# Slot schedule of the early negative-max transposes and the order of their stores to DRAM

A Trainium2 kernel in raw Bass, reviewed for correctness before it was run.

## The reference

~~~python
import numpy as np
import jax
import jax.numpy as jnp
def _softmax(x, axis=-1):
    return jax.nn.softmax(x, axis=axis)
def _gelu(x):
    return jax.nn.gelu(x, approximate=True)
def _silu(x):
    return jax.nn.silu(x)
def _sigmoid(x):
    return jax.nn.sigmoid(x)
def _layernorm(x, axis=-1, eps=1e-05):
    m = jnp.mean(x, axis=axis, keepdims=True)
    v = jnp.var(x, axis=axis, keepdims=True)
    return (x - m) / jnp.sqrt(v + eps)
def _scatter_add(tgt, idx, src, axis=0):
    return tgt.at[idx].add(src)
def _segment_sum(src, seg, n):
    return jax.ops.segment_sum(src, seg, n)
kernel_name = 'mk_recurrent_d1_jaxref_r8_89405d'
def setup_inputs(seed: int=0):
    np.random.seed(seed)
    _w = jnp.asarray
    def _L0_attn_setup():
        import jax, jax.numpy as jnp
        import numpy as np
        D = 128
        H = 16
        DH = D // H
        key = jax.random.key(seed)
        ks = jax.random.split(key, 7)
        s = 0.02
        return {'z': jax.random.normal(ks[0], (8, 128, D), dtype=jnp.float32), 'ln_w': jnp.ones((D,), dtype=jnp.float32), 'ln_b': jnp.zeros((D,), dtype=jnp.float32), 'W_qkv': jax.random.normal(ks[1], (D, 3 * D), dtype=jnp.float32) * s, 'b_qkv': jnp.zeros((3 * D,), dtype=jnp.float32), 'W_proj': jax.random.normal(ks[2], (D, D), dtype=jnp.float32) * s, 'b_proj': jnp.zeros((D,), dtype=jnp.float32)}
    _L0_attn_in = _L0_attn_setup()
    def _L0_ffn_setup():
        import jax, jax.numpy as jnp
        import numpy as np
        from jax import lax
        D = 128
        H = 512
        E = 8
        TOPK = 2
        key = jax.random.key(seed)
        ks = jax.random.split(key, 7)
        s = 0.02
        return {'x': jax.random.normal(ks[0], (2, 256, D), dtype=jnp.float32), 'W1': jax.random.normal(ks[1], (E, D, H), dtype=jnp.float32) * s, 'b1': jnp.zeros((E, H), dtype=jnp.float32), 'W2': jax.random.normal(ks[2], (E, H, D), dtype=jnp.float32) * s, 'b2': jnp.zeros((E, D), dtype=jnp.float32), 'Wr': jax.random.normal(ks[3], (D, E), dtype=jnp.float32) * s, 'br': jnp.zeros((E,), dtype=jnp.float32)}
    _L0_ffn_in = _L0_ffn_setup()
    _d = {'L0_attn_z': _L0_attn_in['z'], 'L0_attn_ln_w': _L0_attn_in['ln_w'], 'L0_attn_ln_b': _L0_attn_in['ln_b'], 'L0_attn_W_qkv': _L0_attn_in['W_qkv'], 'L0_attn_b_qkv': _L0_attn_in['b_qkv'], 'L0_attn_W_proj': _L0_attn_in['W_proj'], 'L0_attn_b_proj': _L0_attn_in['b_proj'], 'L0_ffn_W1': _L0_ffn_in['W1'], 'L0_ffn_b1': _L0_ffn_in['b1'], 'L0_ffn_W2': _L0_ffn_in['W2'], 'L0_ffn_b2': _L0_ffn_in['b2'], 'L0_ffn_Wr': _L0_ffn_in['Wr'], 'L0_ffn_br': _L0_ffn_in['br']}
    _x0 = _d['L0_attn_z']
    _d['L0_attn_z'] = jax.random.normal(jax.random.fold_in(jax.random.key(seed), 1), (4, 1024, 128), dtype=_x0.dtype)
    del _x0
    return _d
def reference(L0_attn_z, L0_attn_ln_w, L0_attn_ln_b, L0_attn_W_qkv, L0_attn_b_qkv, L0_attn_W_proj, L0_attn_b_proj, L0_ffn_W1, L0_ffn_b1, L0_ffn_W2, L0_ffn_b2, L0_ffn_Wr, L0_ffn_br):
    def _L0_attn_ref(z, ln_w, ln_b, W_qkv, b_qkv, W_proj, b_proj):
        import jax, jax.numpy as jnp
        import numpy as np
        D = 128
        H = 16
        DH = D // H
        b, n, d = z.shape
        mu = jnp.mean(z, axis=-1, keepdims=True)
        var = jnp.var(z, axis=-1, keepdims=True)
        zn = (z - mu) / jnp.sqrt(var + 1e-05) * ln_w + ln_b
        qkv = (zn @ W_qkv + b_qkv).reshape(b, n, 3, H, DH)
        q = qkv[:, :, 0].transpose(0, 2, 1, 3)
        k = qkv[:, :, 1].transpose(0, 2, 1, 3)
        v = qkv[:, :, 2].transpose(0, 2, 1, 3)
        scale = 1.0 / jnp.sqrt(jnp.asarray(DH, dtype=z.dtype))
        scores = jnp.einsum('bhqd,bhkd->bhqk', q, k) * scale
        attn = jax.nn.softmax(scores, axis=-1)
        msa = jnp.einsum('bhqk,bhkd->bhqd', attn, v)
        msa_cat = msa.transpose(0, 2, 1, 3).reshape(b, n, d)
        out = msa_cat @ W_proj + b_proj
        return z + out
    def _L0_ffn_ref(x, W1, b1, W2, b2, Wr, br):
        import jax, jax.numpy as jnp
        import numpy as np
        from jax import lax
        D = 128
        H = 512
        E = 8
        TOPK = 2
        B, S, _ = x.shape
        xf = x.reshape(-1, D)
        logits = xf @ Wr + br
        topv, _ = lax.top_k(logits, TOPK)
        thresh = topv[:, TOPK - 1:TOPK]
        masked = jnp.where(logits >= thresh, logits, -jnp.inf)
        weights = jax.nn.softmax(masked, axis=-1)
        h = jax.nn.gelu(jnp.einsum('td,edh->eth', xf, W1) + b1[:, None, :], approximate=False)
        expert_out = jnp.einsum('eth,ehd->etd', h, W2) + b2[:, None, :]
        out = jnp.einsum('etd,te->td', expert_out, weights)
        return out.reshape(B, S, D)
    x = L0_attn_z
    xn = _layernorm(x, axis=-1)
    s = _L0_attn_ref(xn, L0_attn_ln_w, L0_attn_ln_b, L0_attn_W_qkv, L0_attn_b_qkv, L0_attn_W_proj, L0_attn_b_proj)
    g = _silu(_L0_ffn_ref(xn, L0_ffn_W1, L0_ffn_b1, L0_ffn_W2, L0_ffn_b2, L0_ffn_Wr, L0_ffn_br))
    x = x + s * g
    return x
_drawn_inputs = setup_inputs
def setup_inputs(seed=0):
    import zlib
    import numpy as np
    out = dict(_drawn_inputs(seed))
    spreads = {'L0_attn_ln_w': (1.0, 0.6),
     'L0_attn_ln_b': (0.0, 0.8),
     'L0_attn_b_qkv': (0.0, 0.8),
     'L0_attn_b_proj': (0.0, 0.8),
     'L0_ffn_b1': (0.0, 0.8),
     'L0_ffn_b2': (0.0, 0.1),
     'L0_ffn_br': (0.0, 0.1)}
    factors = {'L0_attn_W_qkv': 8.0, 'L0_attn_W_proj': 8.0, 'L0_ffn_W1': 2.961, 'L0_ffn_W2': 2.671}
    for name, (base, spread) in spreads.items():
        noise = np.random.default_rng([zlib.crc32(name.encode()), seed]).standard_normal(out[name].shape)
        drawn = base * np.exp(spread * noise) if base else spread * noise
        out[name] = jnp.asarray(drawn.astype(out[name].dtype))
    for name, factor in factors.items():
        out[name] = (out[name] * factor).astype(out[name].dtype)
    return out
~~~

## The kernel before

This version failed with a data race:

~~~text
PsumBankConflict: PSUM bank conflict (core 0): Activation READ(psum) and the earlier PE WRITE(psum) both use PSUM bank 5, partitions 0-31, and nothing orders them: the earlier instruction is PE instruction #1447 and engine Activation is only synchronized with PE instructions through #1443. Two engines may not access one 2048-byte PSUM bank within the same 32-partition quadrant at the same time, reads included and whether or not their bytes overlap (here partitions 0-47 on PE and 0-127 on Activation): the bank is one single-ported RAM per partition and the hardware does not arbitrate. On trn2 the NEFF runs to completion and NRT reports TRAINIUM_NC_ERROR_TYPE_PSUM_COLLISION (NRT_EXEC_COMPLETED_WITH_ERR, code 1004), a colliding read can return corrupted data and a colliding Activation or DVE write is mostly dropped; measured for every pairing of a PE write, an Activation read or write and a DVE read or write in one block, clean across quadrants and across banks. Order the two with a semaphore wait, or put them on different banks. (neuron-cc's scheduler fences such pairs, in a pass concourse does not run; Tile serializes the accesses to each PSUM bank.)
[cut]
~~~

Parts that the change does not touch are left out, as marked.

~~~python
from contextlib import ExitStack
import concourse.bass as bass
from concourse import mybir
ALU = mybir.AluOpType
ACT = mybir.ActivationFunctionType
AX = mybir.AxisListType
F32 = mybir.dt.float32
F32R = mybir.dt.float32r
BF16 = mybir.dt.bfloat16
I32 = mybir.dt.int32
P = 128
TG = 512
TT = TG // P
PARTS = 3
SLOTS = 6
Q_PARTS = (0, 1, 2, 0, 1, 0)
K_PARTS = (0, 1, 0, 1, 0, 2)
HALF = 64
VC = 32
EPS = 1e-5
RSQRT_GUESS = 0x5F3759DF
NEWTON = 3
class Chain:
    def __init__(self, eng, sem):
        self.eng, self.sem, self.n = eng, sem, 0
    def mark(self, ins):
        self.n += 1
        ins.then_inc(self.sem, 1)
    def sync(self):
        self.eng.wait_ge(self.sem, self.n)
    def end(self):
        self.sync()
        self.eng.sem_inc(self.sem, -self.n)
        self.n = 0
def run_slots(slots, *plans):
    for s in slots:
        for plan, shift in plans:
            for step in plan.get(s + shift, []):
                step()
def attention_and_experts(nc, x, ln_w, ln_b, w_qkv, b_qkv, w_proj, b_proj, w1, b1, w2, b2, w_r, b_r, out):
    B, N, D = x.shape
    E, _, HID = w1.shape
    H = 16
    DH = D // H
    SCALE = float(DH) ** -0.5
    NG = B * N // TG
    HC = HID // P
    HT = E * HC
    KT = N // P
    NT = N // P
    RAW = 8
    LAG = 8
    PAIRS = B * H // 2
    PB = H // 2
    QROWS = DH * SLOTS
    SROWS = QROWS + PARTS
    VR = DH + 1
    PR = 4
    MXR = 3
    SC = HID // P - 1
    HS = E * SC
    HR = 4
    FR = 3
    WBR = 4
    NM = 2 * PARTS * NT
    assert D == P and N % TG == 0 and N // TG == 2 and HID % P == 0 and SROWS <= HALF
    x_g = x.rearrange("b (g t p) d -> (b g) p t d", p=P, t=TT)
    out_g = out.rearrange("b (g t p) d -> (b g) p t d", p=P, t=TT)
    q_dram = nc.dram_tensor("q_rows_dram", (B, D, SLOTS, N), BF16, kind="Internal").ap()
    k_dram = nc.dram_tensor("k_rows_dram", (B, D, SLOTS, N), BF16, kind="Internal").ap()
    w_dram = nc.dram_tensor("expert_w_dram", (NG, TT, E, P), F32, kind="Internal").ap()
    m_dram = nc.dram_tensor("neg_max_dram", (PAIRS, NM, P), BF16, kind="Internal").ap()
    with ExitStack() as ctx:
        def sb(name, shape, dt=F32, c=ctx):
            return c.enter_context(nc.sbuf_tensor(name, shape, dt))
        def sem(name):
            return ctx.enter_context(nc.semaphore(name))
        xh = sb("xn_t_hi", [P, NG, TG], F32R)
        xl = sb("xn_t_lo", [P, NG, TG], F32R)
        ffn = sb("ffn_t", [P, NG, TG])
        v_sb = sb("v_sb", [P, B * KT, H, VR])
        q_s = sb("q_stack", [P, 2, N], BF16)
        k_s = sb("k_stack", [P, 2, N], BF16)
        q_m = sb("q_max_stack", [P, 2, N], BF16)
        k_m = sb("k_max_stack", [P, 2, N], BF16)
        ident = sb("ident", [P, P])
        ident_b = sb("ident_b", [P, P], BF16)
        cols = sb("cols", [P, 64])
        mx = sb("neg_max_half", [P, MXR, 2, 2 * NT])
        nm = sb("neg_max_rest", [P, 2, 2, NT])
        nmp = sb("neg_max_parts", [P, 2, 2, PARTS, NT], BF16)
        nmT = sb("neg_max_t", [NM, 2, P], BF16)
        ffn_ctx = ExitStack()
        fs = lambda name, shape, dt=F32: sb(name, shape, dt, ffn_ctx)
        w1h = fs("w1_hi", [P, E, HID], F32R)
        w1l = fs("w1_lo", [P, E, HID], F32R)
        w2h = fs("w2_hi", [P, E, SC * D], F32R)
        w2l = fs("w2_lo", [P, E, SC * D], F32R)
        w2f = fs("w2_full", [P, E, D])
        wbc = fs("expert_w_bc", [P, WBR, TG])
        hh = fs("h_hi", [P, HR, TG], F32R)
        hl = fs("h_lo", [P, HR, TG], F32R)
        h32 = fs("h_split", [P, FR, TG])
        hf = fs("h_full", [P, 2, TG])
        prod = fs("prod", [P, 2, TG])
        acc = fs("acc", [P, TG])
        xz = fs("xz", [P, TT, D])
        xnT = fs("xn_t", [P, TG])
        znT = fs("zn_t", [P, TG])
        qkf = fs("qk_full", [P, 2, TG])
        qkp = fs("qk_parts", [P, 2, PARTS, TG], BF16)
        wqkv_sb = fs("wqkv_sb", [P, 3 * D])
        wr_sb = fs("wr_sb", [P, E])
        bv_bc = fs("bv_bc", [P, D])
        br_bc = fs("br_bc", [P, E])
        st1 = fs("bn_parts", [P, TT, 6])
        mv = fs("mean_var", [P, TT, 2])
        nwt = fs("newton", [P, 5, TT])
        guess = fs("guess", [P, TT], I32)
        lg = fs("logits", [P, TT, E])
        top = fs("top8", [P, TT, 8])
        rt = fs("router", [P, 6, TT, E])
        rs = fs("router_sum", [P, 2, TT])
        wT = fs("w_t", [TT * E, P])
        rows = acc[0:48, 0:P]
        ffn_ctx.close()
        w_raw = ffn
        att_ctx = ExitStack()
        ats = lambda name, shape, dt=F32: sb(name, shape, dt, att_ctx)
        p_sb = ats("p_ring", [P, PR, 2, 2, TG])
        wp_sb = ats("wp_sb", [P, D])
        o_sb = ats("o_sb", [P, 2, TG])
        rden = ats("rden", [P, 2, 2, 2, TT])
        msa = ats("msa", [P, B * NT, D])
        msaT = ats("msa_t", [P, 2, TG])
        y = ats("y", [P, NG, TG])
        x_out = ats("x_out", [P, NG, TT, D])
        att_ctx.close()
        psum = ctx.enter_context(nc.psum_tensor("psum", [P, 8 * TG], F32))
        bank = [psum[:, i * TG:(i + 1) * TG] for i in range(8)]
        b5, b6, b7 = bank[5], bank[4], bank[7]
        scores_bank = [psum[:, 2 * i * TG:(2 * i + 2) * TG] for i in range(2)]
        o_bank = bank[4]
        ring = [bank[5], bank[6], bank[7]]
        early_bank = psum[:, 6 * TG:8 * TG].rearrange("p (b k) -> p b k", b=2)
        MAXES = [(p, t, c) for p in range(PAIRS) for t in range(NT) for c in range(2)]
        EARLY = 8 * 2 * NT
        EARLY_PAIRS = EARLY // (2 * NT)
        BLOCKS = PAIRS * KT
        O_TURN = 5
        MAX_BLOCKS = BLOCKS - 2 * KT
        RING = []
        ring_at = {}
        def max_upto(n):
            return min(len(MAXES), EARLY + -(-(n * (len(MAXES) - EARLY)) // MAX_BLOCKS))
        def done_block(p):
            return next(n for n in range(BLOCKS) if max_upto(n + 1) >= (p + 1) * 2 * NT)
        min_at = {done_block(p) + 1: p for p in range(EARLY_PAIRS, PAIRS)}
        turn_at = {done_block(p) + 2: p for p in range(EARLY_PAIRS, PAIRS)}
        def on_ring(item):
            ring_at[item] = len(RING)
            RING.append(item)
        def block_items(n):
            p, kt = divmod(n, KT)
            maxes = [("max", m, hh) for m in range(max_upto(n), max_upto(n + 1)) for hh in range(2)]
            turns = []
            if n in turn_at:
                turns.append(("mT", turn_at[n]))
            if kt == O_TURN and p > 0:
                turns.append(("oT", p - 1))
            return maxes, turns
        for n in range(BLOCKS):
            maxes, turns = block_items(n)
            for item in maxes[:2] + turns + maxes[2:]:
                on_ring(item)
        TAIL = BLOCKS - KT + O_TURN + 1
        EARLY_AT = [HT + 4 + (27 * m) // 16 for m in range(EARLY)]
        EARLY_DONE = [EARLY_AT[(p + 1) * 2 * NT - 1] for p in range(EARLY_PAIRS)]
        EARLY_TURN = [2 * HT + 2, 2 * HT + 28, 3 * HT + 26, 4 * HT + 26, 5 * HT + 26, 6 * HT + 10, 7 * HT + 5, 8 * HT + 1]
        EARLY_MIN = [d + 2 for d in EARLY_DONE]
        def ring_bank(item):
            return ring[ring_at[item] % len(ring)]
        def ring_free(eng, item):
            at = ring_at[item] - len(ring)
            if at < 0:
                return
            kind, k = RING[at][:2]
            if kind == "max":
                eng.wait_ge(S("R"), EARLY + 2 * (k - EARLY) + RING[at][2] + 1)
            elif kind == "mT":
                eng.wait_ge(S("mTc"), k + 1)
            else:
                eng.wait_ge(S("od"), k + 1)
        def maxes_of(p):
            m = (p + 1) * 2 * NT
            return m if m <= EARLY else EARLY + 2 * (m - EARLY)
        C_B1, C_B2 = 0, HT
        C_LNW, C_LNB, C_BQ, C_BK, C_BP = (HT + E + i for i in range(5))
        NROW = HT + E + 5
        BESIDE = NG - NG // B
        POOL_GATES = range(2 * BESIDE // 3)
        DVE_GATES = [g for g in range(NG) if g not in POOL_GATES]
        def col(i):
            return cols[:, i:i + 1]
        sems = {}
        def S(name):
            if name not in sems:
                sems[name] = sem("s_" + name)
            return sems[name]
        s_wbc = [sem(f"s_wbc{e}") for e in range(E)]
        def wait(eng, name, it, per, k):
            if isinstance(it, int):
                if it * per + k > 0:
                    eng.wait_ge(S(name), it * per + k)
            else:
                eng.wait_ge(S(name), it * per + k)
        def weights_lo(eng, n):
            e, slot = n // 2, n % RAW
            hi, lo = ((w1h, w1l), (w2h, w2l))[n % 2]
            eng.wait_ge(S("w_hi"), n + 1)
            w = HID if n % 2 == 0 else SC * D
            eng.tensor_tensor(lo[:, e, :], w_raw[:, slot, 0:w], hi[:, e, :].bitcast(F32), ALU.subtract)\
                .then_inc(S("w_lo_v" if n < RAW else "w_lo_p"), 1)
        def G(t, g):
            return t[:, g, :] if isinstance(g, int) else t[:, bass.ds(g, 1), :].rearrange("p a t -> p (a t)")
        def split(i):
            return i % HC < SC
        def nth(i):
            return (i // HC) * SC + min(i % HC, SC)
        def by_vector(i):
            return i % HC == 0
        def hl_done(eng, g, i):
            if i < 0:
                g, i = g - 1, i + HT
            if g < 0:
                return
            if by_vector(i):
                eng.wait_ge(S("hl_v"), g * E + i // HC + 1)
            else:
                eng.wait_ge(S("hl_p"), (g * E + i // HC) * (SC - 1) + i % HC)
        def gelu_done(eng, g, i):
            if i < 0:
                g, i = g - 1, i + HT
            if g < 0:
                return
            if split(i):
                eng.wait_ge(S("h32"), g * HS + nth(i) + 1)
            else:
                eng.wait_ge(S("hf"), g * E + i // HC + 1)
        def chunk(j):
            return (j // SC) * HC + j % SC
        block = ctx.enter_context(nc.Block())
        AHEAD = {13: 0, 14: 1, 17: 2, 22: 3}
        AHEAD_V = {15: 0, 16: 1, 20: 2, 22: 3}
        def prepare_first(pre, experts, extra=None, ahead=AHEAD):
            run_slots(range(HT), (pre(0), 0), (extra or {}, 0),
                      ({at: experts(0).get(k, []) for at, k in ahead.items()}, 0))
        def expert_phase(experts, pre, first=None, extra=None):
            full = range(HT)
            extra = extra or {}
            for g in range(NG):
                now = {k: steps for k, steps in experts(g).items() if g or k not in AHEAD.values()}
                plans = [(first or {}, 0)] if g == 0 else [(experts(g - 1), HT)]
                plans.append((extra, g * HT))
                if g + 1 < NG:
                    plans.append((pre(g + 1), 0))
                plans.append((now, 0))
                run_slots(full, *plans)
            run_slots(range(LAG), (experts(NG - 1), HT), (extra, NG * HT))
        QP_ST = 6 * 16
        def sp_weight(sp, n):
            e, slot = n // 2, n % RAW
            if n >= RAW:
                sp.wait_ge(S("w_lo_v"), n - RAW + 1)
            dst = w_raw[:, slot, :]
            if n % 2 == 0:
                sp.dma_start(dst, w1[e, :, :]).then_inc(S(f"w_raw{slot}"), 16)
            else:
                sp.dma_start(dst[:, 0:SC * D].rearrange("p (c d) -> p c d", c=SC),
                             w2[e, 0:SC * P, :].rearrange("(c p) d -> p c d", p=P)).then_inc(S(f"w_raw{slot}"), 16)
        def sp_load_x(sp, g):
            wait(sp, "t2", g, 1, 0)
            src = x_g[g] if isinstance(g, int) else x_g[bass.ds(g, 1)].rearrange("a p t d -> (a p) t d")
            sp.dma_start(xz[:, :, :], src).then_inc(S("x"), 16)
        def sp_store_w(sp, g):
            wait(sp, "wT", g, 1, 1)
            dst = w_dram[g] if isinstance(g, int) else w_dram[bass.ds(g, 1)].rearrange("a t e p -> (a t) e p")
            sp.dma_start(dst.rearrange("t e p -> (t e) p"), wT[:, :]).then_inc(S("w_st"), 16)
        def sp_store_qk(sp, g):
            b, half = g // 2, g % 2
            tokens = slice(half * TG, (half + 1) * TG) if isinstance(g, int) else bass.ds(half * TG, TG)
            def batch(t):
                return t[b] if isinstance(g, int) else t[bass.ds(b, 1)].rearrange("a r i t -> (a r) i t")
            wait(sp, "qp", g, 2, 1)
            dst = batch(q_dram)[:, :, tokens]
            sp.dma_start(dst[:, 0:3, :], qkp[:, 0, :, :]).then_inc(S("qp_st"), 16)
            sp.dma_start(dst[:, 3:5, :], qkp[:, 0, 0:2, :]).then_inc(S("qp_st"), 16)
            sp.dma_start(dst[:, 5:6, :], qkp[:, 0, 0:1, :]).then_inc(S("qp_st"), 16)
            wait(sp, "qp", g, 2, 2)
            dst = batch(k_dram)[:, :, tokens]
            sp.dma_start(dst[:, 0:2, :], qkp[:, 1, 0:2, :]).then_inc(S("qp_st"), 16)
            sp.dma_start(dst[:, 2:4, :], qkp[:, 1, 0:2, :]).then_inc(S("qp_st"), 16)
            sp.dma_start(dst[:, 4:6, :], qkp[:, 1, 0:3:2, :]).then_inc(S("qp_st"), 16)
        def sp_wbc(sp, g, e):
            if e == 0:
                wait(sp, "w_st", g, 16, 16)
            wait(sp, "stt", g, E, e + 1 - WBR)
            src = w_dram[g, :, e, :] if isinstance(g, int) else \
                w_dram[bass.ds(g, 1), :, e, :].rearrange("a t p -> (a t) p")
            sp.dma_start(wbc[:, e % WBR, :].rearrange("p (t c) -> p t c", t=TT), src.partition_broadcast(P))\
                .then_inc(s_wbc[e], 16)
        def sp_rows(sp, p, q_to, k_to, name):
            b, slot = p // PB, p % 2
            for hh in range(2):
                h = 2 * (p % PB) + hh
                for t, to in ((q_dram, q_to), (k_dram, k_to)):
                    rows_of = t[b].rearrange("(h d) s t -> h (d s) t", d=DH)[h]
                    sp.dma_start(to[HALF * hh:HALF * hh + QROWS, slot, :], rows_of).then_inc(S(f"{name}{slot}"), 16)
        def sp_store_max(sp, p):
            sp.wait_ge(S("mTc"), p + 1)
            sp.dma_start(m_dram[p], nmT[:, p % 2, :]).then_inc(S("m_st"), 16)
        def sp_load_max(sp, p):
            slot = p % 2
            sp.wait_ge(S("m_st"), 16 * (p + 1))
            for hh in range(2):
                sp.dma_start(q_s[HALF * hh + QROWS:HALF * hh + SROWS, slot, :],
                             m_dram[p].rearrange("(h i t) c -> h i (t c)", h=2, i=PARTS)[hh])\
                    .then_inc(S(f"m_ld{slot}"), 16)
        def sp_max_rows(sp, p):
            if p > 1:
                sp.wait_ge(S("M"), (p - 1) * 2 * NT)
            sp_rows(sp, p, q_m, k_m, "mst")
        def sp_score_rows(sp, p):
            if p > 1:
                sp.wait_ge(S("S"), 2 * KT * (p - 1))
            sp_rows(sp, p, q_s, k_s, "st")
            sp_load_max(sp, p)
        @block.sync
        def _(sp):
            sp_load_x(sp, 0)
            for r0, r1, src in ((0, HT, b1.rearrange("e (c p) -> (e c) p", p=P)), (HT, HT + E, b2),
                                (C_LNW, C_LNW + 1, ln_w.rearrange("(a p) -> a p", a=1)),
                                (C_LNB, C_LNB + 1, ln_b.rearrange("(a p) -> a p", a=1)),
                                (C_BQ, C_BQ + 2, b_qkv[0:2 * D].rearrange("(a p) -> a p", p=P)),
                                (C_BP, C_BP + 1, b_proj.rearrange("(a p) -> a p", a=1))):
                sp.dma_start(rows[r0:r1, :], src).then_inc(S("rows"), 16)
            sp.dma_start(wqkv_sb[:, :], w_qkv).then_inc(S("const"), 16)
            sp.dma_start(wr_sb[:, :], w_r).then_inc(S("const"), 16)
            sp.dma_start(bv_bc[:, :], b_qkv[2 * D:3 * D].partition_broadcast(P)).then_inc(S("const"), 16)
            sp.dma_start(br_bc[:, :], b_r.partition_broadcast(P)).then_inc(S("const"), 16)
            for n in range(RAW):
                sp_weight(sp, n)
            sp_load_x(sp, 1)
            def spread_w(g, es=range(E)):
                for e in es:
                    sp_wbc(sp, g, e)
            sp.dma_start(w2f[:, :, :], w2.rearrange("e (c p) d -> p e c d", p=P)[:, :, SC, :]).then_inc(S("w2f"), 16)
            for n in range(RAW, RAW + 3):
                sp_weight(sp, n)
            sp_store_w(sp, 0)
            spread_w(0, range(WBR))
            for n in range(RAW + 3, 2 * E):
                sp_weight(sp, n)
            sp_store_qk(sp, 0)
            spread_w(0, range(WBR, E))
            for g in range(1, NG):
                sp_store_w(sp, g)
                sp_store_qk(sp, g)
                if g == 1:
                    sp.wait_ge(S("ones"), 1)
                    sp.wait_ge(S("qp_st"), 2 * QP_ST)
                    for p in range(2):
                        sp_max_rows(sp, p)
                if g in (2, 3):
                    sp_max_rows(sp, g)
                if g + 1 < NG:
                    sp_load_x(sp, g + 1)
                spread_w(g)
                if g > 2:
                    sp_max_rows(sp, g + 1)
                for p in ([], [], [0], [1], [2], [3], [4, 5], [6])[g]:
                    sp_store_max(sp, p)
            for p in range(2):
                sp_score_rows(sp, p)
            sp_store_max(sp, 7)
            sp.wait_ge(S("qp_st"), NG * QP_ST)
            sp_max_rows(sp, EARLY_PAIRS + 1)
            sp.wait_ge(S("m2"), NG * HT)
            sp.wait_ge(S("acc"), NG * (E - 1))
            sp.dma_start(wp_sb[:, :], w_proj).then_inc(S("wp"), 16)
            for g in range(NG):
                sp.dma_start(x_out[:, g, :, :], x_g[g]).then_inc(S("tx"), 16)
            for n in range(BLOCKS):
                p, kt = divmod(n, KT)
                if kt == 1 and 1 <= p < PAIRS - 1:
                    sp_score_rows(sp, p + 1)
                for q in range(EARLY_PAIRS, PAIRS):
                    if n == done_block(q) and q + 2 < PAIRS:
                        sp_max_rows(sp, q + 2)
                if n in turn_at:
                    sp_store_max(sp, turn_at[n])
            for g in range(NG):
                wait(sp, "ty", 0, 0, g + 1)
                sp.dma_start(out_g[g], x_out[:, g, :, :]).then_inc(S("out"), 16)
            sp.wait_ge(S("out"), 16 * NG)
            sp.wait_ge(S("qp_st"), NG * QP_ST)
            sp.wait_ge(S("w_st"), NG * 16)
            sp.wait_ge(S("m_st"), PAIRS * 16)
        @block.gpsimd
        def _(pool):
            for n, t in enumerate((ident, ident_b)):
                pool.memset(t[:, :], 0.0).then_inc(S("pool"), 1)
                pool.wait_ge(S("pool"), n + 1)
                pool.affine_select(out=t[:, :], in_=t[:, :], compare_op=ALU.not_equal, fill=1.0, base=0,
                                   pattern=[[-1, P]], channel_multiplier=1).then_inc(S("ident"), 1)
            ch = Chain(pool, S("pool_own"))
            def pre(g):
                def rest(w):
                    def step():
                        wait(pool, "p0", g, 2, w + 1)
                        pool.tensor_tensor(qkf[:, w, :], qkf[:, w, :], qkp[:, w, 0, :], ALU.subtract)\
                            .then_inc(S("r1"), 1)
                    return step
                def third(w):
                    def step():
                        wait(pool, "p1", g, 2, w + 1)
                        pool.tensor_tensor(qkp[:, w, 2, :], qkf[:, w, :], qkp[:, w, 1, :], ALU.subtract)\
                            .then_inc(S("qp"), 1)
                    return step
                return {4: [newton(g, 1)], 10: [newton(g, 2)], 21: [rest(0)], 22: [rest(1)],
                        25: [third(0)], 26: [third(1)]}
            def neg_parts(p):
                slot = p % 2
                pool.wait_ge(S("mn"), p + 1)
                if p > 1:
                    pool.wait_ge(S("mT"), p - 1)
                r = nm[:, slot, :, :]
                part = [nmp[:, slot, :, i, :] for i in range(PARTS)]
                ch.mark(pool.tensor_copy(part[0], r))
                ch.sync()
                ch.mark(pool.tensor_tensor(r, r, part[0], ALU.subtract))
                ch.sync()
                ch.mark(pool.tensor_copy(part[1], r))
                ch.end()
                pool.tensor_tensor(part[2], r, part[1], ALU.subtract).then_inc(S("nmp"), 1)
            def newton(g, k):
                def step():
                    if isinstance(g, int) and g == 0:
                        return
                    y, hv, a = (nwt[:, i, :] for i in (1 if k == 1 else 4, 2, 3))
                    wait(pool, "guess", g, 2, k)
                    for n in range(NEWTON):
                        ch.mark(pool.tensor_tensor(a, y, y, ALU.mult))
                        ch.sync()
                        ch.mark(pool.tensor_tensor(a, a, hv, ALU.mult))
                        ch.sync()
                        ch.mark(pool.tensor_scalar(a, a, 1.5, None, ALU.add))
                        if n < NEWTON - 1:
                            ch.sync()
                            ch.mark(pool.tensor_tensor(y, y, a, ALU.mult))
                            ch.sync()
                    ch.end()
                    pool.tensor_tensor(y, y, a, ALU.mult).then_inc(S("nwt"), 1)
                return step
            def experts(g):
                def add(e):
                    def step():
                        wait(pool, "stt", g, E, e + 1)
                        if e > 1:
                            wait(pool, "acc", g, E - 1, e - 1)
                        pool.tensor_tensor(acc[:, :], acc[:, :], prod[:, e % 2, :], ALU.add).then_inc(S("acc"), 1)
                    return step
                def low_h(i):
                    def step():
                        j = nth(i)
                        wait(pool, "h32", g, HS, j + 1)
                        before = chunk(j - HR) if j >= HR else chunk(j - HR + HS) - HT
                        wait(pool, "m2", g, HT, before + 1)
                        pool.tensor_tensor(hl[:, (g * HS + j) % HR, :], h32[:, (g * HS + j) % FR, :],
                                           hh[:, (g * HS + j) % HR, :].bitcast(F32), ALU.subtract)\
                            .then_inc(S("hl_p"), 1)
                    return step
                plan = {4 * e + 8: [add(e)] for e in range(1, E - 1)}
                for i in range(HT):
                    if split(i) and not by_vector(i):
                        plan.setdefault(i, []).append(low_h(i))
                return plan
            def padding():
                pool.memset(k_s[:, :, :], 1.0).then_inc(S("ones"), 1)
                pool.memset(v_sb[:, :, :, DH:VR], 1.0).then_inc(S("v_ones"), 1)
            prepare_first(pre, experts, {11: [padding]})
            expert_phase(experts, pre,
                         first={2 * (n - RAW) + 4: [lambda n=n: weights_lo(pool, n)] for n in range(RAW, 2 * E)},
                         extra={EARLY_MIN[p] + 1: [lambda p=p: neg_parts(p)] for p in range(EARLY_PAIRS)})
            pool.wait_ge(S("m2"), NG * HT)
            pool.wait_ge(S("acc"), NG * (E - 1))
            for p in range(EARLY_PAIRS, PAIRS):
                g = p - EARLY_PAIRS
                if g < NG:
                    pool.tensor_tensor(y[:, g, :], xh[:, g, :].bitcast(F32), xl[:, g, :].bitcast(F32),
                                       ALU.add).then_inc(S("xf"), 1)
                neg_parts(p)
            for k, g in enumerate(POOL_GATES):
                wait(pool, "gate", 0, 0, g + 1)
                wait(pool, "y", 0, 0, g + 1)
                pool.tensor_tensor(y[:, g, :], y[:, g, :], ffn[:, g, :], ALU.mult).then_inc(S("yg_p"), 1)
        @block.scalar
        def _(act):
            act.wait_ge(S("cols_t"), 1)
            act.activation(cols[:, 0:NROW], b7[:, 0:NROW], ACT.Copy).then_inc(S("cols"), 1)
            def weights_hi(n):
                e, slot = n // 2, n % RAW
                hi = (w1h, w2h)[n % 2]
                act.wait_ge(S(f"w_raw{slot}"), 16 * (n // RAW + 1))
                w = HID if n % 2 == 0 else SC * D
                act.activation(hi[:, e, :], w_raw[:, slot, 0:w], ACT.Copy).then_inc(S("w_hi"), 1)
            def pre(g):
                def x_t():
                    wait(act, "t1", g, 1, 1)
                    wait(act, "xl", g, 1, 0)
                    wait(act, "lg", g, 1, 0)
                    act.activation(xnT[:, :], b5[:, :], ACT.Copy).then_inc(S("xnT"), 1)
                def z_t():
                    if isinstance(g, int) and g == 0:
                        act.wait_ge(S("cols"), 1)
                    wait(act, "t2", g, 1, 1)
                    wait(act, "v", g, 1, 0)
                    act.activation(znT[:, :], b6[:, :], ACT.Identity, scale=col(C_LNW), bias=col(C_LNB))\
                        .then_inc(S("znT"), 1)
                def z_scale():
                    wait(act, "nwt", g, 2, 2)
                    wait(act, "t1", g, 1, 1)
                    for t in range(TT):
                        i = act.activation(xz[:, t, :], xz[:, t, :], ACT.Copy, scale=nwt[:, 4, t:t + 1])
                    i.then_inc(S("zn"), 1)
                def qk(w):
                    def step():
                        wait(act, ("q", "k")[w], g, 1, 1)
                        wait(act, "qp", g, 2, w - 1)
                        bk, bias = ((b5, C_BQ), (b6, C_BK))[w]
                        act.activation(qkf[:, w, :], bk[:, :], ACT.Identity, bias=col(bias))\
                            .then_inc(S(("qf", "kf")[w]), 1)
                    return step
                def tanh():
                    wait(act, "dlt", g, 1, 1)
                    act.activation(rt[:, 1, :, :], rt[:, 0, :, :], ACT.Tanh, scale=0.5).then_inc(S("th"), 1)
                def w_t():
                    wait(act, "wt", g, 1, 1)
                    wait(act, "w_st", g, 16, 0)
                    act.activation(wT[:, :], b5[0:TT * E, 0:P], ACT.Copy).then_inc(S("wT"), 1)
                return {10: [x_t], 13: [z_scale], 15: [z_t], 17: [tanh], 19: [qk(0)], 21: [qk(1)], 23: [w_t]}
            def experts(g):
                def gelu(i):
                    def step():
                        wait(act, "h", g, HT, i + 1)
                        up = bank[i % 2][:, :]
                        if not split(i):
                            wait(act, "m2", g, HT, i + 1 - 2 * HC)
                            act.activation(hf[:, (i // HC) % 2, :], up, ACT.Gelu, bias=col(C_B1 + i))\
                                .then_inc(S("hf"), 1)
                            return
                        j = nth(i)
                        before = chunk(j - HR) if j >= HR else chunk(j - HR + HS) - HT
                        wait(act, "m2", g, HT, before + 1)
                        act.activation(hh[:, (g * HS + j) % HR, :], up, ACT.Gelu, bias=col(C_B1 + i))\
                            .then_inc(S("hh"), 1)
                        hl_done(act, g, chunk(j - FR) if j >= FR else chunk(j - FR + HS) - HT)
                        act.activation(h32[:, (g * HS + j) % FR, :], up, ACT.Gelu, bias=col(C_B1 + i))\
                            .then_inc(S("h32"), 1)
                    return step
                return {i: [gelu(i)] for i in range(HT)}
            def neg_max_t(p, early=False):
                m_tr = (b5 if early else ring_bank(("mT", p)))[0:NM, 0:P // 2].bitcast(BF16)
                act.wait_ge(S("mT"), p + 1)
                if p > 1:
                    act.wait_ge(S("m_st"), 16 * (p - 1))
                act.activation(nmT[:, p % 2, :], m_tr, ACT.Copy).then_inc(S("mTc"), 1)
            def hi(ns):
                return [lambda n=n: weights_hi(n) for n in ns]
            prepare_first(pre, experts, {9: hi(range(2)), 12: hi(range(2, 4)), 18: hi(range(4, RAW))})
            expert_phase(experts, pre, first={2 * (n - RAW) + 2: hi([n]) for n in range(RAW, 2 * E)},
                         extra={EARLY_TURN[p] + 1: [lambda p=p: neg_max_t(p, early=True)] for p in range(EARLY_PAIRS)})
            def o_copy(p):
                act.wait_ge(S("PV"), KT * (p + 1))
# ... lines 585 to 604 left out
        def _(pe):
# ... lines 606 to 609 left out
            def pre(g):
                def t1():
                    wait(pe, "xn", g, 1, 1)
                    wait(pe, "wT", g, 1, 0)
                    turned = sum(t < (g - 1) * HT + 9 for t in EARLY_TURN)
                    if turned:
                        pe.wait_ge(S("mTc"), turned)
# ... lines 617 to 713 left out
            def m_t(p, early=False):
                pe.wait_ge(S("nmp"), p + 1)
                if early:
                    pe.wait_ge(S("wT"), min(NG, (EARLY_TURN[p] - 22) // HT + 2))
                else:
                    ring_free(pe, ("mT", p))
# ... lines 720 to 725 left out
            for p in range(EARLY_PAIRS):
                beside.setdefault(EARLY_TURN[p], []).append(lambda p=p: m_t(p, early=True))
            prepare_first(pre, experts)
            expert_phase(experts, pre, extra=beside)
# ... lines 730 to 1091 left out
_INS = ["L0_attn_z", "L0_attn_ln_w", "L0_attn_ln_b", "L0_attn_W_qkv", "L0_attn_b_qkv", "L0_attn_W_proj",
        "L0_attn_b_proj", "L0_ffn_W1", "L0_ffn_b1", "L0_ffn_W2", "L0_ffn_b2", "L0_ffn_Wr", "L0_ffn_br"]
def kernel(**inputs):
# ... lines 1095 to 1100 left out
    for name in _INS:
        a = _np.ascontiguousarray(inputs[name])
        arrays[f"in_{name}_dram"] = a
        args.append(nc.dram_tensor(f"in_{name}_dram", a.shape, _mybir.dt.from_np(a.dtype), kind="ExternalInput").ap())
    shape = inputs["L0_attn_z"].shape
    args.append(nc.dram_tensor("out_0_dram", shape, _mybir.dt.float32, kind="ExternalOutput").ap())
# ... lines 1107 to 1110 left out
~~~

## The change

The kernel computes row maxima for the first eight head pairs while the expert phase still runs, and turns them through PSUM bank 5 in gaps left by the next group's preparation. The change moves the sixth pair's turn to slot 26 of its group, where pairs 2 to 4 already sit, so that it comes after the last reader of bank 5 in that group. The store of that pair to `m_dram` moves one group later on the sync queue to match. The arithmetic is unchanged.

~~~diff
--- before.py
+++ after.py
@@ -175,9 +175,9 @@
                 on_ring(item)
         TAIL = BLOCKS - KT + O_TURN + 1
         EARLY_AT = [HT + 4 + (27 * m) // 16 for m in range(EARLY)]
         EARLY_DONE = [EARLY_AT[(p + 1) * 2 * NT - 1] for p in range(EARLY_PAIRS)]
-        EARLY_TURN = [2 * HT + 2, 2 * HT + 28, 3 * HT + 26, 4 * HT + 26, 5 * HT + 26, 6 * HT + 10, 7 * HT + 5, 8 * HT + 1]
+        EARLY_TURN = [2 * HT + 2, 2 * HT + 28, 3 * HT + 26, 4 * HT + 26, 5 * HT + 26, 6 * HT + 26, 7 * HT + 5, 8 * HT + 1]
         EARLY_MIN = [d + 2 for d in EARLY_DONE]
         def ring_bank(item):
             return ring[ring_at[item] % len(ring)]
         def ring_free(eng, item):
@@ -377,9 +377,9 @@
                     sp_load_x(sp, g + 1)
                 spread_w(g)
                 if g > 2:
                     sp_max_rows(sp, g + 1)
-                for p in ([], [], [0], [1], [2], [3], [4, 5], [6])[g]:
+                for p in ([], [], [0], [1], [2], [3], [4], [5, 6])[g]:
                     sp_store_max(sp, p)
             for p in range(2):
                 sp_score_rows(sp, p)
             sp_store_max(sp, 7)
~~~

## The check

The check is the build for the chip, then a run in the instruction-level simulator with its race detector on. The run must end, and the outputs must be finite and agree with the reference within bounds. The ways it can end:

A. it passes
B. a data race: two accesses to the same memory (SBUF, PSUM or DRAM) that nothing orders, a PSUM bank conflict among them
C. a semaphore race: a wait that different increments can meet, or an increment or clear that is not ordered with a wait and can change what the wait sees
D. deadlock or hang: instructions wait on each other for ever, whether the build finds the cycle, the simulator stops, or the run times out
E. NaN or inf turns up in an output or on the way
F. wrong values: finite, but they differ from the reference by more than the check allows
G. a read of memory that was never written or still holds another tile's data, or an access out of bounds
H. the build refuses the kernel: no space, an operand or instruction that the hardware rules do not allow, or a check of the builder such as low-precision accumulation
I. the chip stops the program with an error

## The review, before the run

Sizes: NG=8, HT=32, KT=NT=8, PAIRS=32, BLOCKS=256, EARLY=128, EARLY_PAIRS=8.

**Bank 5 around the moved turn.** The old turn, slot 202, was slot 10 of group 6. It lay between `t1` and `x_t`, which reads all of `b5`. The Trainium skill (PSUM — Partial Sum Buffer) makes that an error per bank and quadrant.
- The new turn is 218, slot 26. Its wait is `wT >= min(8, (218-22)//32+2)` = 8, which is `w_t` of pre(7) at Activation slot 215. `x_t` and `qk(0)` come earlier in Activation order. Closed.
- `t1` for g=7 counts turns below 201, which is 5 before and after the change. Unchanged.
- `m_t(6)` at 229 waits only `wT >= 8` and `nmp >= 7`, and `wT` = 8 now precedes `neg_max_t(5)` at Activation slot 219. Another path orders them. Pool runs `low_h(1)` of group 7 (slot 225) before `neg_parts(6)` (slot 226), and that step waits on `h32` from a later gelu. Then `nmp` carries it to PE. Closed.

**`nmp`, `mT`, `nmT`.**
- `neg_parts(5)` is at 199, before 218. `neg_parts(7)` at 253 needs `mT >= 6`. Safe.
- `neg_max_t(6)` at 230 needs `m_st >= 80`, and store 4 is issued in the sync loop's g=6. `neg_max_t(7)` at 258 needs 96, and store 5 follows `spread_w(7)`, which needs `stt >= 60`. No cycle.
- Stores 5 and 6 can be in flight together on `m_st`. The Trainium skill (DMA: Bandwidth & Descriptors) warns about sharing a semaphore this way. Stores 0 and 1 already had the same unordered structure at `neg_max_t(2)` and were not reported, so this is a lesser risk.

**Row loads in the expert phase.** `sp_max_rows(8)` needs `M >= 112`, reached at slot 223. The loads for pairs 4 to 7 come before their first max slots (144, 171, 198, 225). Safe.

**Attention phase.** The old run stopped in group 6, so it gives no evidence for anything after that.
- `max_upto(n)` is 128 + ceil(1.6n). `max_upto(239)` is 511 and `max_upto(240)` is 512, so `done_block(31)` = 239 and `turn_at[241] = 31`.
- Block 241 is p=30, kt=1. There the sync loop first meets `if kt == 1 and 1 <= p < PAIRS - 1: sp_score_rows(sp, p + 1)`, that is `sp_score_rows(31)`.
- That calls `sp_load_max(31)`, whose wait is `sp.wait_ge(S("m_st"), 16 * (p + 1))` = 512.
- The stores issued by then are 0 to 7 before the loop and 8 to 30 at blocks 11, 21, …, 231. That is 31 stores, so `m_st` ends at 496.
- Store 31 is issued by `if n in turn_at: sp_store_max(sp, turn_at[n])`, later in the same trip and on the same in-order queue. Sync waits for a DMA it has not yet issued.
- No visible line other than `sp_store_max` raises `m_st`, and the closing `m_st >= PAIRS * 16` agrees with a total of exactly 512.
- Earlier pairs are safe. Store q falls at block 11+10(q-8), and its load at 8(q-1)+1. For q=30 that is 231 against 233. Only q=31 ties, 241 against 241, and the tie goes the wrong way.

With sync stuck, `q_s` never gets pair 31's max rows, its scores cannot proceed, and the output stores are never reached.

**Other points.** Shapes, dtypes and numerics are untouched by the change. The hidden part is the PE hand-over of bank 5 from `neg_max_t(7)` to the first `ring` use: `ring_free` returns without a wait for the first three items. A bank conflict there would show first.

The least trusted place is the sync engine's block loop at n=241.

Chances: A 5%, B 10%, C 5%, D 74%, E 1%, F 2%, G 1%, H 1%, I 1%.

Forecast: D

## The result

The version failed with a semaphore race.

~~~text
SemaphoreRace: Activation (I-3513) waits for semaphore $132 s_m_st >= 96, which can be met by SP (I-370) (incremented it to 96) and also by SP (I-372) (incremented it to 112): on hardware the wait may pass after either.
~~~

## The repair

A later version passed the same check. Against the failing version:

~~~diff
--- before.py
+++ after.py
@@ -312,35 +312,34 @@
         def sp_rows(sp, p, q_to, k_to, name):
             b, slot = p // PB, p % 2
             for hh in range(2):
                 h = 2 * (p % PB) + hh
                 for t, to in ((q_dram, q_to), (k_dram, k_to)):
                     rows_of = t[b].rearrange("(h d) s t -> h (d s) t", d=DH)[h]
                     sp.dma_start(to[HALF * hh:HALF * hh + QROWS, slot, :], rows_of).then_inc(S(f"{name}{slot}"), 16)
         def sp_store_max(sp, p):
             sp.wait_ge(S("mTc"), p + 1)
-            sp.dma_start(m_dram[p], nmT[:, p % 2, :]).then_inc(S("m_st"), 16)
+            sp.dma_start(m_dram[p], nmT[:, p % 2, :]).then_inc(S(f"m_st{p % 2}"), 16)
         def sp_load_max(sp, p):
             slot = p % 2
-            sp.wait_ge(S("m_st"), 16 * (p + 1))
+            sp.wait_ge(S(f"m_st{slot}"), 16 * (p // 2 + 1))
             for hh in range(2):
                 sp.dma_start(q_s[HALF * hh + QROWS:HALF * hh + SROWS, slot, :],
                              m_dram[p].rearrange("(h i t) c -> h i (t c)", h=2, i=PARTS)[hh])\
                     .then_inc(S(f"m_ld{slot}"), 16)
         def sp_max_rows(sp, p):
             if p > 1:
                 sp.wait_ge(S("M"), (p - 1) * 2 * NT)
             sp_rows(sp, p, q_m, k_m, "mst")
         def sp_score_rows(sp, p):
             if p > 1:
                 sp.wait_ge(S("S"), 2 * KT * (p - 1))
             sp_rows(sp, p, q_s, k_s, "st")
-            sp_load_max(sp, p)
         @block.sync
         def _(sp):
             sp_load_x(sp, 0)
             for r0, r1, src in ((0, HT, b1.rearrange("e (c p) -> (e c) p", p=P)), (HT, HT + E, b2),
                                 (C_LNW, C_LNW + 1, ln_w.rearrange("(a p) -> a p", a=1)),
                                 (C_LNB, C_LNB + 1, ln_b.rearrange("(a p) -> a p", a=1)),
                                 (C_BQ, C_BQ + 2, b_qkv[0:2 * D].rearrange("(a p) -> a p", p=P)),
                                 (C_BP, C_BP + 1, b_proj.rearrange("(a p) -> a p", a=1))):
                 sp.dma_start(rows[r0:r1, :], src).then_inc(S("rows"), 16)
@@ -376,42 +375,46 @@
                 if g + 1 < NG:
                     sp_load_x(sp, g + 1)
                 spread_w(g)
                 if g > 2:
                     sp_max_rows(sp, g + 1)
                 for p in ([], [], [0], [1], [2], [3], [4], [5, 6])[g]:
                     sp_store_max(sp, p)
             for p in range(2):
                 sp_score_rows(sp, p)
+                sp_load_max(sp, p)
             sp_store_max(sp, 7)
             sp.wait_ge(S("qp_st"), NG * QP_ST)
             sp_max_rows(sp, EARLY_PAIRS + 1)
             sp.wait_ge(S("m2"), NG * HT)
             sp.wait_ge(S("acc"), NG * (E - 1))
             sp.dma_start(wp_sb[:, :], w_proj).then_inc(S("wp"), 16)
             for g in range(NG):
                 sp.dma_start(x_out[:, g, :, :], x_g[g]).then_inc(S("tx"), 16)
             for n in range(BLOCKS):
                 p, kt = divmod(n, KT)
                 if kt == 1 and 1 <= p < PAIRS - 1:
                     sp_score_rows(sp, p + 1)
+                if kt == 4 and 1 <= p < PAIRS - 1:
+                    sp_load_max(sp, p + 1)
                 for q in range(EARLY_PAIRS, PAIRS):
                     if n == done_block(q) and q + 2 < PAIRS:
                         sp_max_rows(sp, q + 2)
                 if n in turn_at:
                     sp_store_max(sp, turn_at[n])
             for g in range(NG):
                 wait(sp, "ty", 0, 0, g + 1)
                 sp.dma_start(out_g[g], x_out[:, g, :, :]).then_inc(S("out"), 16)
             sp.wait_ge(S("out"), 16 * NG)
             sp.wait_ge(S("qp_st"), NG * QP_ST)
             sp.wait_ge(S("w_st"), NG * 16)
-            sp.wait_ge(S("m_st"), PAIRS * 16)
+            for slot in range(2):
+                sp.wait_ge(S(f"m_st{slot}"), PAIRS // 2 * 16)
         @block.gpsimd
         def _(pool):
             for n, t in enumerate((ident, ident_b)):
                 pool.memset(t[:, :], 0.0).then_inc(S("pool"), 1)
                 pool.wait_ge(S("pool"), n + 1)
                 pool.affine_select(out=t[:, :], in_=t[:, :], compare_op=ALU.not_equal, fill=1.0, base=0,
                                    pattern=[[-1, P]], channel_multiplier=1).then_inc(S("ident"), 1)
             ch = Chain(pool, S("pool_own"))
             def pre(g):
@@ -567,19 +570,19 @@
                         hl_done(act, g, chunk(j - FR) if j >= FR else chunk(j - FR + HS) - HT)
                         act.activation(h32[:, (g * HS + j) % FR, :], up, ACT.Gelu, bias=col(C_B1 + i))\
                             .then_inc(S("h32"), 1)
                     return step
                 return {i: [gelu(i)] for i in range(HT)}
             def neg_max_t(p, early=False):
                 m_tr = (b5 if early else ring_bank(("mT", p)))[0:NM, 0:P // 2].bitcast(BF16)
                 act.wait_ge(S("mT"), p + 1)
                 if p > 1:
-                    act.wait_ge(S("m_st"), 16 * (p - 1))
+                    act.wait_ge(S(f"m_st{p % 2}"), 16 * (p // 2))
                 act.activation(nmT[:, p % 2, :], m_tr, ACT.Copy).then_inc(S("mTc"), 1)
             def hi(ns):
                 return [lambda n=n: weights_hi(n) for n in ns]
             prepare_first(pre, experts, {9: hi(range(2)), 12: hi(range(2, 4)), 18: hi(range(4, RAW))})
             expert_phase(experts, pre, first={2 * (n - RAW) + 2: hi([n]) for n in range(RAW, 2 * E)},
                          extra={EARLY_TURN[p] + 1: [lambda p=p: neg_max_t(p, early=True)] for p in range(EARLY_PAIRS)})
             def o_copy(p):
                 act.wait_ge(S("PV"), KT * (p + 1))
                 if p > 1:
~~~

## Which parts matter

Each of these was run through the same check:

- only the part of the repair at lines 321 to 324 (from `sp.dma_start(m_dram[p], nmT[:, p % 2, :]).then_inc(S("m_st"), 16)`) of the failing version: deadlocked ("DeadlockException: Deadlock detected! / simulate(): machine quiescent with 38 timeline(s) still parked — deadlock: /   core 0 I-13417: parked on SemWait { wait: SyncWait { sync_type: semaphore, id: 150, ant_name: Some("s_h32"), wait_mode: sem_ge_imm, wait_value: Some(94), wait_reg: None }, receive_overhead_ns: 11 }")
- only the part of the repair at lines 385 to 385 (from `sp_store_max(sp, 7)`) of the failing version: failed with a data race ("RaceCondition: Single-core race (core 0) / WRITE(q_stack) without proper synchronization with prior op WRITE(q_stack) that updates s_m_ld0 to 16, but this WRITE only waited on s_m_ld0 >= 0. Both are SDMA packets (numbered per (queue, engine) ring, over the whole run, in the order their producers registered them): prior is packets on HWDGE queue of SP (qSPDynamicHW) engines 0,1,2 (#202 on engine 0); current is packets on HWDGE queue of SP (qSPDynamicHW) engines 0,1,2 (#204 on engine 0): same ring (engine 0), but no packet from #202 up to (not including) #")
- only the part of the repair at lines 576 to 576 (from `act.wait_ge(S("m_st"), 16 * (p - 1))`) of the failing version: deadlocked ("DeadlockException: Deadlock detected! / simulate(): machine quiescent with 38 timeline(s) still parked — deadlock: /   core 0 I-13417: parked on SemWait { wait: SyncWait { sync_type: semaphore, id: 148, ant_name: Some("s_h32"), wait_mode: sem_ge_imm, wait_value: Some(94), wait_reg: None }, receive_overhead_ns: 11 }")
- the repair without its part at lines 321 to 324 (from `sp.dma_start(m_dram[p], nmT[:, p % 2, :]).then_inc(S("m_st"), 16)`) of the failing version: deadlocked ("DeadlockException: Deadlock detected! / simulate(): machine quiescent with 38 timeline(s) still parked — deadlock: /   core 0 I-13418: parked on SemWait { wait: SyncWait { sync_type: semaphore, id: 150, ant_name: Some("s_h32"), wait_mode: sem_ge_imm, wait_value: Some(94), wait_reg: None }, receive_overhead_ns: 11 }")
- the repair without its part at lines 337 to 337 (from `sp_load_max(sp, p)`) of the failing version: failed with a data race ("RaceCondition: Single-core race (core 0) / WRITE(q_stack) without proper synchronization with prior op WRITE(q_stack) that updates s_m_ld0 to 16, but this WRITE only waited on s_m_ld0 >= 0. Both are SDMA packets (numbered per (queue, engine) ring, over the whole run, in the order their producers registered them): prior is packets on HWDGE queue of SP (qSPDynamicHW) engines 0,1,2 (#202 on engine 0); current is packets on HWDGE queue of SP (qSPDynamicHW) engines 0,1,2 (#204 on engine 0): same ring (engine 0), but no packet from #202 up to (not including) #")
- the repair without its part at lines 385 to 385 (from `sp_store_max(sp, 7)`) of the failing version: deadlocked ("DeadlockException: Deadlock detected! / simulate(): machine quiescent with 29 timeline(s) still parked — deadlock: /   core 0 I-14051: parked on SemWait { wait: SyncWait { sync_type: semaphore, id: 130, ant_name: Some("s_M"), wait_mode: sem_ge_imm, wait_value: Some(129), wait_reg: None }, receive_overhead_ns: 7 }")

## Why

**The fault.** All 32 stores of `nmT` raise one semaphore: `sp.dma_start(m_dram[p], nmT[:, p % 2, :]).then_inc(S("m_st"), 16)`. Activation waits on it before reusing an `nmT` slot: `act.wait_ge(S("m_st"), 16 * (p - 1))`. A value of 96 there means p=7, so the wait is in `neg_max_t(7)`. It protects slot 1, which store 5 reads. Store 5 is the sixth store and takes `m_st` to 96. Store 6 is the seventh and takes it to 112. These match the tool's I-370 and I-372.

The list `([], [], [0], [1], [2], [3], [4], [5, 6])[g]` issues both in the last trip of the sync loop, g=7. The only thing between them is `sp.wait_ge(S("mTc"), p + 1)`, which concerns Activation's copies and says nothing of store 5's completion. `neg_max_t(6)` sits at Activation slot 230 and `neg_max_t(7)` at slot 258. Store 6 can therefore be in flight while Activation waits for 96, and its increments can fill the count.

Stores in different groups are separated. `sp_wbc` with e=0 makes sync wait on `w_st`, raised by a DMA issued after the previous group's store on the same queue. Both transfers have a leading size divisible by 16 (48 and 32 rows). The Trainium skill (DMA: Bandwidth & Descriptors) says an engine's semaphore increment lands only after its earlier writes. That is a reading of why waits 16 to 80 drew no report; the tool does not state it.

The old list had `[4, 5]` together, with the same shape against the wait for 80. The old run stopped at the PSUM conflict, so that pair was never judged.

**What removes it.** Three places act together: the split into `m_st0` and `m_st1` at lines 321–324, the matching Activation wait at 576, and the closing loop over `slot`. `neg_max_t(7)` now waits for `m_st1 >= 48`, reached by stores 1, 3 and 5. Store 6 raises `m_st0`. The next raise of `m_st1` is store 7, which needs `mTc >= 8` and hence `neg_max_t(7)` itself. Each semaphore has at most one outstanding store at such a wait, so this is a cure and not a silencing.

The runs of parts agree that 321–324 and 576 belong together. Either one alone, or the repair without 321–324, deadlocks with a wait for `s_h32` to reach 94. That value is group 3, j=21, the gelu at slot 124. Activation's `neg_max_t(2)` stands before it, at slot 123, waiting on a semaphore that nobody raises.

**What is separate.** Moving `sp_load_max` out of `sp_score_rows` (lines 337 and 385, and the `kt == 4` insertion) does not touch the reported race. By the code it removes a second fault: at block 241, `sp_load_max(31)` waits for store 31, which the sync queue issues later in the same trip. The move puts the load at block 244. Runs with half of the move only show that loading twice races on `q_stack`, and that omitting the first two loads hangs.

The semaphore split without the load move is not run, so the hang at block 241 is a count from the code and was observed in no run.

## On a chip

Yes, in principle: the Trainium skill (DMA: Bandwidth & Descriptors) reports that two DMAs in flight on one semaphore let the earlier one's wait pass too soon on trn2. Here Activation could overwrite `nmT` slot 1 while store 5 still reads it, putting wrong maxima for pair 5 into `m_dram`. How often the timing would allow it is shown by nothing.

## The review in hindsight

The review saw the right pair and let it go: "Stores 5 and 6 can be in flight together on `m_st`", then "Stores 0 and 1 already had the same unordered structure at `neg_max_t(2)` and were not reported, so this is a lesser risk." That stores 0 and 1 have "the same unordered structure" was stated without comparing the waits between them.

Stores 0 and 1 are issued in groups 2 and 3. Between them sync passes, for e=0, `wait(sp, "w_st", g, 16, 16)`, a wait on a DMA issued after store 0 on the same queue. Stores 5 and 6 stand side by side in one list with only an `mTc` wait between. Writing out sync's waits between each two successive stores, then matching 96 to `neg_max_t(7)`, would have shown the difference. C was given 5%.

The forecast of D rested on `sp_load_max(31)` at block 241. The arithmetic there holds and the repair moves that very load, but it lies in the attention phase. The race at Activation slot 258, in the tail of the expert phase, comes first. The review applied the question of what stops the run first to a bank conflict, and did not apply it to the semaphore it had just doubted.

## What to carry to other kernels

When a change regroups DMAs that raise one counting semaphore, list for every wait the increments that can be in flight at that moment. If a second DMA can be issued before the first is known complete, the intermediate value names neither of them. Give each buffer slot its own semaphore, and check that the next DMA that raises it cannot be issued until the waiter has passed or the earlier DMA is known complete. Before calling a pair safe because a similar pair passed, compare the waits that stand between the two members of each pair.
